# A change to a kernel

A Trainium2 kernel in raw Bass. Each change is traced through the code before it is run; then its result is given, and at the end why.

## The kernel

This version passes the check below. Parts that the changes do not touch are left out, as marked.

~~~python
import concourse.bass as bass
from concourse import mybir
from contextlib import ExitStack
F32, I32, BF16 = mybir.dt.float32, mybir.dt.int32, mybir.dt.bfloat16
ALU = mybir.AluOpType
ACT = mybir.ActivationFunctionType
AX = mybir.AxisListType
N, F, E = 12500, 128, 200000
H, HD, KINDS, EC = 4, 32, 3, 64
NP, NW, WB = 128, 98, 7
NWIN = NW // WB
NPAIR = NWIN // 2
NPAD = NP * NW
N_TAIL = N - NP * (NW - 1)
TE = 128
FULL, REM = E // TE, E % TE
HB = 16
NPASS = -(-(FULL + 1) // (2 * HB))
# ... lines 19 to 28 left out
RW = F + 2 * H
TW = F + H + KINDS * H
# ... lines 31 to 35 left out
BUCKETS, DUMMY, TENS, PACK = 100, 98, 10, 8
GROUP_TILES = 4
GROUP = GROUP_TILES * TE
NGROUP = NT * TE // GROUP + BUCKETS + 4
SUM_W = F + 2
# ... lines 41 to 43 left out
        self.sem, self.base = sem, 0
    def at(self, n):
        return self.base + n
    def close(self, n):
        self.base += n
# ... lines 49 to 59 left out
def build(nc, a, out, ctx):
    def sb(name, shape, dt=F32, at=ctx):
        return at.enter_context(nc.sbuf_tensor(name, shape, dt))
# ... lines 63 to 102 left out
    stored = [count(f"stored{s}") for s in range(2)]
    tab_stored = [count(f"tab_stored{s}") for s in range(2)]
    gathered = [count(f"gathered{s}") for s in range(4)]
    idx_ready = [count(f"idx_ready{s}") for s in range(4)]
    onehot_ready = [count(f"onehot_ready{s}") for s in range(2)]
    sums_ready = [count(f"sums_ready{s}") for s in range(2)]
    evacuated = [count(f"evacuated{s}") for s in range(2)]
    scattered = [count(f"scattered{k}") for k in range(SLOTS)]
    window_in = [count(f"window_in{s}") for s in range(2)]
    nodes_in = [count(f"nodes_in{k}") for k in range(NWIN)]
# ... lines 113 to 117 left out
    pause = count("pause")
    setup_dma = count("setup_dma")
# ... lines 120 to 192 left out
        def _(dve):
            nc.vector.memset(edge_i[:, 0, CHT:NCH, :], int(PAD_DST))
            nc.vector.memset(edge_i[:, 1, CHT:NCH, :], 0)
        @block.sync
        def _(sp):
            for t, s in loads:
                full = t[:, :] if len(t.shape) == 2 else t[:, :, :]
                sp.dma_start(full, s, allow_slow_non_contiguous=True).then_inc(setup_dma.sem, 16)
            setup_dma.close(16 * len(loads))
            sp.wait_ge(setup_dma.sem, setup_dma.at(0))
    with nc.Block() as block:
        @block.gpsimd
        def _(pool):
            for k in range(SLOTS):
                pool.dma_start(primed[4 + k:5 + k, :], zeros[0:1, 0:1]).then_inc(scattered[k].sem, 16)
            for k in scattered:
                k.close(16)
                pool.wait_ge(k.sem, k.at(0))
# ... lines 211 to 226 left out
        def _(act):
            act.wait_ge(c["dve_setup"].sem, c["dve_setup"].at(2))
            nc.scalar.activation(bn1_scale[:, :], bn1_shift[:, :], ACT.Sqrt)
            nc.scalar.activation(bn2_scale[:, :], bn2_shift[:, :], ACT.Sqrt).then_inc(c["act_setup"].sem, 1)
# ... lines 231 to 287 left out
        def _(pe):
            pe.wait_ge(c["dve_setup"].sem, c["dve_setup"].at(1))
            for k in range(NCH):
                for j, s in enumerate((edge_f[:, 0, k, :], edge_f[:, 1, k, :], ranks[:, k, :])):
                    n = 3 * k + j
                    if n >= 8:
                        pe.wait_ge(c["x_turned_out"].sem, c["x_turned_out"].at(n - 7))
                    nc.tensor.transpose(bank(n % 8)[:, 0:128], s, ident[:, :]).then_inc(c["pe_setup"].sem, 1)
        @block.sync
        def _(sp):
            sp.wait_ge(c["dve_setup"].sem, c["dve_setup"].at(2))
            sp.dma_start(keys.rearrange("(c p) k -> p c k", p=128), key_out[:, :, :]).then_inc(setup_dma.sem, 16)
            sp.dma_start(starts_d.rearrange("(c p) k -> p c k", p=128), marks[:, :, :]).then_inc(setup_dma.sem, 16)
            setup_dma.close(32)
            sp.wait_ge(setup_dma.sem, setup_dma.at(0))
# ... lines 303 to 358 left out
        def _(pe):
            pe.wait_ge(c["pool_setup"].sem, c["pool_setup"].at(1))
            for k in range(2):
                for q in range(4):
                    nc.tensor.matmul(bank(4 * k + q)[:, 0:WIDE], pick[:, k, :], dst_T[:, q * WIDE:(q + 1) * WIDE],
                                     start=True, stop=True).then_inc(c["pe_setup"].sem, 1)
            for q in range(4):
                pe.wait_ge(c["x_turned_out"].sem, c["x_turned_out"].at(q + 1))
                nc.tensor.matmul(bank(4 + q)[:, 0:WIDE], pick[:, 1, :], rank_T[:, q * WIDE:(q + 1) * WIDE],
                                 start=True, stop=True).then_inc(c["normed_turned"].sem, 1)
# ... lines 369 to 420 left out
    before = sb("before", [NP, NP], at=work)
# ... lines 422 to 430 left out
    with nc.Block() as block:
# ... lines 432 to 454 left out
        def _(act):
            with act.Fori(0, NPAIR) as i:
                for s in range(2):
                    for j in range(DVE_WINDOWS, WB):
                        w = bass.ds((2 * i + s) * WB + j, 1)
                        ins = nc.scalar.activation(bank(4, 4)[0:NP, 0:NT], first_bc[0:NP, :], ACT.Sign, bias=node_half[:, w],
                                                   scale=-1.0, accum_out=tiles_at[:, w]).then_inc(act_chain.sem, 1)
                        act.wait_ge(act_chain.sem, act_chain.at((2 * i + s) * (WB - DVE_WINDOWS) + j - DVE_WINDOWS + 1))
                    act.sem_inc(half_searched.sem, 1)
        @block.vector
        def _(dve):
# ... lines 466 to 508 left out
            def compare(i, s):
                n = 2 * i + s
                histogram(n)
                dve.wait_ge(gathered[s].sem, gathered[s].at(16 * WB * (i + 1)))
# ... lines 513 to 582 left out
        def _(sp):
            for n, k in enumerate((*stored, *tab_stored)):
                sp.dma_start(primed[n:n + 1, :], zeros[0:1, 0:1]).then_inc(k.sem, 16)
                k.close(16)
                sp.wait_ge(k.sem, k.at(0))
            sp.wait_ge(setup_dma.sem, setup_dma.at(0))
    with nc.Block() as block:
        @block.scalar
        def _(act):
            nc.scalar.activation(dinv[:, :], dinv[:, :], ACT.Sqrt)
# ... lines 593 to 610 left out
    def load_nodes(eng, tile, t, k, sem):
        if whole(t, k):
            eng.dma_start(tile, node_rows(t, k)).then_inc(sem, 16)
        else:
            first = k * WB * NP
            eng.dma_start(tile[:, 0:WB - 1, :], t[first:first + (WB - 1) * NP, :].rearrange("(w p) f -> p w f", p=NP)
                          ).then_inc(sem, 16)
            eng.dma_start(tile[0:N_TAIL, WB - 1, :], t[N - N_TAIL:N, :]).then_inc(sem, 16)
    def store_nodes(eng, t, k, tile, sem):
        if whole(t, k):
            eng.dma_start(node_rows(t, k), tile).then_inc(sem, 16)
        else:
            first = k * WB * NP
            eng.dma_start(t[first:first + (WB - 1) * NP, :].rearrange("(w p) f -> p w f", p=NP), tile[:, 0:WB - 1, :]
                          ).then_inc(sem, 16)
            eng.dma_start(t[N - N_TAIL:N, :], tile[0:N_TAIL, WB - 1, :]).then_inc(sem, 16)
    def moves(t, k):
        return 1 if whole(t, k) else 2
    def rows(t):
# ... lines 630 to 634 left out
    def node_table(kind, x_in, tab_in, tab_out):
        buf = ExitStack()
# ... lines 637 to 689 left out
            def _(dve):
                if messages:
                    nc.vector.memset(rows_in[:, NW - 1, :], 0.0).then_inc(c["dve_setup"].sem, 1)
        with nc.Block() as block:
            @block.sync
            def _(sp):
                if messages:
                    sp.wait_ge(c["dve_setup"].sem, c["dve_setup"].at(1))
                for k in range(NWIN):
                    load_nodes(sp, rows_in[:, columns(k), :], source, k, nodes_in[k].sem)
                if messages:
                    sp.wait_ge(c["gate_ready"].sem, c["gate_ready"].at(1))
                    for first in range(0, BUCKETS, 20):
                        _, at = nc.values_load_multi_w_load_instructions(
                            last_rows_i[0:1, first:first + 20], engines=(mybir.EngineType.SP,), min_val=0,
                            max_val=(NGROUP - 1) * GROUP)
# ... lines 706 to 732 left out
            def _(pe):
                def turn(k):
                    if messages:
                        pe.wait_ge(nodes_in[k].sem, nodes_in[k].at(16 * moves(source, k)))
# ... lines 737 to 796 left out
            def _(dve):
                def scaled(k):
                    dve.wait_ge(rows_in_sem[k].sem, rows_in_sem[k].at(16 * WB))
                    dve.wait_ge(nodes_in[k].sem, nodes_in[k].at(16 * moves(source, k)))
# ... lines 801 to 808 left out
                for k in range(NWIN):
# ... lines 810 to 815 left out
                    else:
# ... lines 817 to 820 left out
                        dve.sem_inc(c["table_out"].sem, 1)
# ... lines 822 to 836 left out
    def node_layer(kind, x_in, x_out, tab_in, tab_out, sums_in=None):
        buf = ExitStack()
# ... lines 839 to 868 left out
            def _(dve):
                if not whole(x_in, NWIN - 1):
                    nc.vector.memset(xb[:, NW - 1, :], 0.0).then_inc(c["dve_setup"].sem, 1)
        with nc.Block() as block:
            @block.sync
            def _(sp):
                def load_own(k):
                    load_nodes(sp, own[:, k % 2, :, :], tab_in, k, window_in[k % 2].sem)
                if not whole(x_in, NWIN - 1):
                    sp.wait_ge(c["dve_setup"].sem, c["dve_setup"].at(1))
                for k in range(NWIN):
                    load_nodes(sp, xb[:, columns(k), :], x_in, k, nodes_in[k].sem)
                    if k < 2 and has_own:
                        load_own(k)
                for k in range(NWIN):
# ... lines 884 to 890 left out
                    store_nodes(sp, x_out, k, nx[:, k % 2, :, :], stored[k % 2].sem)
# ... lines 892 to 894 left out
                for s in range(2):
                    sp.wait_ge(stored[s].sem, stored[s].at(16 * (NPAIR + s * (moves(x_out, NWIN - 1) - 1))))
                    if has_table:
                        sp.wait_ge(tab_stored[s].sem, tab_stored[s].at(16 * NPAIR))
            if has_agg:
                @block.gpsimd
                def _(pool):
                    for w in range(NW):
                        nc.gpsimd.indirect_dma_start(agg[:, w, :], None, run_rows,
                                                     bass.IndirectOffsetOnAxis(ap=node_row[:, w:w + 1], axis=0)
                                                     ).then_inc(rows_in_sem[w // WB].sem, 16)
                    if kind == "L2b":
                        for w in range(NW):
                            if w % WB == 0:
                                pool.wait_ge(c["table_out"].sem, c["table_out"].at(w // WB + 1))
                            nc.gpsimd.indirect_dma_start(kd_edge, bass.IndirectOffsetOnAxis(ap=spot[:, w:w + 1], axis=0),
                                                         kd_node[:, w, :], None).then_inc(gathered[2].sem, 16)
                        pool.wait_ge(gathered[2].sem, gathered[2].at(16 * NW))
            @block.tensor
            def _(pe):
                def update(k):
                    if kind == "L0":
                        pe.wait_ge(nodes_in[k].sem, nodes_in[k].at(16 * moves(x_in, k)))
# ... lines 918 to 967 left out
            def _(act):
# ... lines 969 to 985 left out
                for k in range(NWIN):
# ... lines 987 to 995 left out
                    act.wait_ge(stored[k % 2].sem, stored[k % 2].at(16 * (k // 2)))
# ... lines 997 to 1004 left out
            def _(dve):
                def update(k):
# ... lines 1007 to 1010 left out
                    if has_agg:
                        dve.wait_ge(nodes_in[k].sem, nodes_in[k].at(16 * moves(x_in, k)))
# ... lines 1013 to 1021 left out
                    if kind == "L1":
                        ch.link(nc.vector.tensor_tensor(now, by_window(degree, k), rows(m["nb2_rows"]), ALU.mult))
                        nc.vector.scalar_tensor_tensor(now, xk, 2.0, now, ALU.mult, ALU.add).then_inc(c["batch_done"].sem, 1)
                    if kind == "L2b":
                        dve.wait_ge(window_in[k % 2].sem, window_in[k % 2].at(16 * (k // 2 + 1)))
                        ch.link(nc.vector.tensor_tensor(now, agg_of(k), own[:, k % 2, :, :], ALU.add))
                        dve.sem_inc(c["agg_scaled"].sem, 1)
                        ch.link(nc.vector.tensor_tensor(now, now, by_window(dinv, k), ALU.mult))
                        ch.link(nc.vector.tensor_tensor(now, now, rows(m["gcn_b2_rows"]), ALU.add))
                        nc.vector.tensor_tensor(now, now, xk, ALU.add).then_inc(c["product_out"].sem, 1)
                    if kind == "L3":
# ... lines 1033 to 1036 left out
                        nc.vector.tensor_tensor(now, xk, rows(m["bout_rows"]), ALU.add).then_inc(c["batch_done"].sem, 1)
# ... lines 1038 to 1048 left out
                def add_product(k):
                    now = res_of(k)
                    dve.wait_ge(c["product"].sem, c["product"].at(k + 1))
                    if kind == "L0":
                        ins = nc.vector.tensor_tensor(now, pM, rows(m["b2_rows"]), ALU.add)
# ... lines 1054 to 1058 left out
                def norm(k):
                    ch = Chain(dve, norm_chain, per_norm, k)
                    now = res_of(k)
                    if kind in ("L0", "L2b"):
                        dve.wait_ge(c["activated"].sem, c["activated"].at(k + 1))
                        if kind == "L0":
                            dve.wait_ge(nodes_in[k].sem, nodes_in[k].at(16 * moves(x_in, k)))
# ... lines 1066 to 1080 left out
                def table(k):
# ... lines 1082 to 1084 left out
                    if kind == "L0":
                        ins = nc.vector.tensor_tensor(tk, pV, rows(m["nb1_rows"]), ALU.add)
# ... lines 1087 to 1105 left out
        for k in range(NWIN):
            nodes_in[k].close(16 * moves(x_in, k))
# ... lines 1108 to 1111 left out
        if kind == "L2b":
            gathered[2].close(16 * NW)
        for s in range(2):
            if has_own:
                window_in[s].close(16 * NPAIR)
            stored[s].close(16 * (NPAIR + s * (moves(x_out, NWIN - 1) - 1)))
            tab_stored[s].close(16 * NPAIR * has_table)
        ran = ["variance", "deviation", "scaled", "normed"]
        ran += {"L0": ["x_turned", "x_turned_out", "agg_scaled", "activated", "exponent"], "L1": ["batch_done"],
                "L2b": ["activated", "agg_scaled"], "L3": ["batch_done", "exponent", "exponent_out", "agg_scaled"]}[kind]
        ran += ["agg_turned", "agg_turned_out", "product"] * has_product + ["product_out"]
        ran += ["normed_turned", "normed_turned_out", "table_product", "table_out"] * has_table
        for k in ran:
            c[k].close(n)
        update_chain.close(per_update * n)
        norm_chain.close(per_norm * n)
    GT, GROUPS = 4, NT // 4
    UT = 8
    def wait(eng, semaphore, n):
        if not isinstance(n, int) or n > 0:
            eng.wait_ge(semaphore.sem, semaphore.at(n))
    run_view = runs.rearrange("(r t) f -> r t f", t=NT)
    def halves(i, s):
        return bass.ds((2 * i + s) * HB, HB)
    def edge_pass(name, tab_in):
        buf = ExitStack()
        got = sb(name + "_got", [TE, 4, UT, F], at=buf)
        onehot = sb(name + "_onehot", [TE, 4, UT, TE], at=buf)
        sums = sb(name + "_sums", [TE, 2, HB, F], at=buf)
# ... lines 1141 to 1160 stand in the diff
                    n = 4 * i + v
                    wait(dve, sums_ready[0], 2 * n - 6)
                    dve.sem_inc(pause.sem, 1)
                    tiles = bass.ds(n * UT, UT)
                    nc.vector.tensor_copy(idx4[:, v, :], src_T[:, tiles]).then_inc(idx_ready[v].sem, 1)
                    nc.vector.tensor_copy(onehot[:, v, :, TE - 1], in_last[:, tiles])
                    nc.vector.tensor_copy(rank4[:, v, :], rank_T[:, tiles]).then_inc(dve_chain.sem, 1)
                    dve.wait_ge(dve_chain.sem, dve_chain.at(n + 1))
                    nc.vector.tensor_tensor(onehot[:, v, :, 0:TE - 1],
                                            numbers[:, 0:TE - 1].unsqueeze(1).to_broadcast([TE, UT, TE - 1]),
                                            rank4[:, v, :].unsqueeze(2).to_broadcast([TE, UT, TE - 1]), ALU.is_equal
                                            ).then_inc(onehot_ready[0].sem, 1)
                for v in range(4):
                    unit(0, v)
                with dve.Fori(1, NPASS) as i:
                    for v in range(4):
# ... lines 1177 to 1197 stand in the diff
                    for v in range(4):
                        s = v // 2
                        if v % 2 == 0:
                            act.wait_ge(stored[s].sem, stored[s].at(16 * i))
                        for q in range(2):
                            act.wait_ge(sums_ready[0].sem, sums_ready[0].at(2 * (4 * i + v) + q + 1))
# ... lines 1204 to 1220 stand in the diff
        for s in range(2):
            stored[s].close(16 * NPASS)
        dve_chain.close(4 * NPASS)
        buf.close()
    def source_pass(sums_in, from_one):
        buf = ExitStack()
        rows_in = sb("rows_in", [TE, 4, UT, F], at=buf)
        onehot = sb("s_onehot", [TE, 4, UT, TE], BF16, at=buf)
        of_bucket = sb("of_bucket", [TE, 4, UT, BUCKETS], BF16, at=buf)
        up_to = sb("up_to", [TE, TE], BF16, at=buf)
        ones_b = sb("ones_b", [TE, TE], BF16, at=buf)
        ident_b = sb("ident_b", [TE, TE], BF16, at=buf)
        pick_last = sb("pick_last", [TE, TE], at=buf)
        turned_hot = sb("turned_hot", [TE, 2, 4, TE], at=buf)
        to_send = sb("to_send", [TE, 4, UT, AW], at=buf)
        picked = sb("s_picked", [TE, 2, 4, BUCKETS], at=buf)
        pos = sb("pos", [TE, 4, UT], at=buf)
        pos_i = sb("pos_i", [TE, 4, UT], I32, at=buf)
        rank4 = sb("s_rank", [TE, 4, UT], at=buf)
        hi4 = sb("s_hi", [TE, 4, UT], at=buf)
        hot_ready, of_ready = onehot_ready
        cum_ready, cum_read, carry_ready = c["ea_turned"], c["ea_out"], c["hid_ready"]
        rows_ready, rows_out = sums_ready[0], evacuated[0]
        rows_loaded = nodes_in[0:4]
# ... lines 1245 to 1258 left out
            def _(dve):
                nc.vector.tensor_copy(ident_b[:, :], ident[:, :])
        def cum(q):
            return bank(q)[:, 0:4 * BUCKETS].rearrange("p (t b) -> p t b", b=BUCKETS)
        with nc.Block() as block:
            @block.sync
            def _(sp):
                def unit(i, v):
                    n = 4 * i + v
                    wait(sp, rows_ready, 2 * n - 6)
                    sp.sem_inc(pause.sem, 1)
                    _, places = nc.values_load_multi_w_load_instructions(
                        tile_place[0:1, bass.ds(n * UT, UT)], engines=(mybir.EngineType.SP,), min_val=0, max_val=N)
                    for t, at in enumerate(places):
                        sp.dma_start(rows_in[:, v, t, :], by_run[bass.ds(at, TE), :]).then_inc(rows_loaded[v].sem, 16)
                for v in range(4):
                    unit(0, v)
                with sp.Fori(1, NPASS) as i:
                    for v in range(4):
                        unit(i, v)
            @block.vector
            def _(dve):
                PER = 5
                def unit(i, v):
                    n = 4 * i + v
                    ch = Chain(dve, dve_chain, PER, n)
                    tiles = bass.ds(n * UT, UT)
                    nc.vector.tensor_copy(hi4[:, v, :], hi_T[:, tiles])
                    ch.link(nc.vector.tensor_copy(rank4[:, v, :], rank_T[:, tiles]))
# ... lines 1288 to 1292 left out
                    dve.sem_inc(pause.sem, 1)
# ... lines 1294 to 1298 left out
                    dve.sem_inc(pause.sem, 1)
                    for q in range(2):
                        dve.wait_ge(carry_ready.sem, carry_ready.at(2 * n + q + 1))
                        dve.sem_inc(pause.sem, 1)
                        nc.vector.tensor_tensor(picked[:, q, :, :], cum(q), of_bucket[:, v, 4 * q:4 * q + 4, :], ALU.mult
                                                ).then_inc(cum_read.sem, 1)
                    for q in range(2):
                        dve.wait_ge(cum_read.sem, cum_read.at(2 * n + q + 1))
                        dve.sem_inc(pause.sem, 1)
                        ch.link(nc.vector.tensor_reduce(pos[:, v, 4 * q:4 * q + 4], picked[:, q, :, :], AX.X, ALU.add))
                    dve.wait_ge(scattered[v].sem, scattered[v].at(16 * UT * i))
                    dve.sem_inc(pause.sem, 1)
                    ch.link(nc.vector.tensor_copy(to_send[:, v, :, F], lo_T[:, tiles]))
                    ch.link(nc.vector.tensor_copy(pos_i[:, v, :], pos[:, v, :]))
                    dve.sem_inc(idx_ready[v].sem, 1)
                    assert ch.n == PER
                for v in range(4):
                    unit(0, v)
                with dve.Fori(1, NPASS) as i:
                    for v in range(4):
                        unit(i, v)
                dve_chain.close(PER * 4 * NPASS)
            @block.tensor
            def _(pe):
                def unit(i, v):
                    n = 4 * i + v
                    pe.wait_ge(of_ready.sem, of_ready.at(n + 1))
                    pe.sem_inc(pause.sem, 1)
                    for q in range(2):
                        wait(pe, cum_read, 2 * n + q - 1)
                        pe.wait_ge(carry_ready.sem, carry_ready.at(2 * n + q))
                        pe.sem_inc(pause.sem, 1)
# ... lines 1331 to 1337 left out
                    for q in range(2):
                        wait(pe, counts_out, 2 * n + q - 1)
                        pe.sem_inc(pause.sem, 1)
# ... lines 1341 to 1345 left out
                    for q in range(2):
                        pe.wait_ge(counts_out.sem, counts_out.at(2 * n + q + 1))
                        wait(pe, rows_out, 2 * n + q - 1)
                        pe.sem_inc(pause.sem, 1)
# ... lines 1350 to 1353 left out
                for v in range(4):
                    unit(0, v)
                with pe.Fori(1, NPASS) as i:
                    for v in range(4):
                        unit(i, v)
            @block.scalar
            def _(act):
                def unit(i, v):
# ... lines 1362 to 1375 left out
                for v in range(4):
                    unit(0, v)
                with act.Fori(1, NPASS) as i:
                    for v in range(4):
                        unit(i, v)
            @block.gpsimd
            def _(pool):
# ... lines 1383 to 1385 left out
                with pool.Fori(0, NPASS) as i:
                    for v in range(4):
                        pool.wait_ge(idx_ready[v].sem, idx_ready[v].at(i + 1))
                        pool.wait_ge(rows_out.sem, rows_out.at(2 * (4 * i + v) + 2))
                        pool.sem_inc(pause.sem, 1)
                        for t in range(UT):
                            nc.gpsimd.indirect_dma_start(by_source, bass.IndirectOffsetOnAxis(ap=pos_i[:, v, t:t + 1], axis=0),
# ... lines 1393 to 1395 left out
        for v in range(4):
            scattered[v].close(16 * UT * NPASS)
            rows_loaded[v].close(16 * UT * NPASS)
            idx_ready[v].close(NPASS)
# ... lines 1400 to 1404 left out
    def source_sums(sums_in, from_one):
        buf = ExitStack()
# ... lines 1407 to 1413 left out
        hot_ready, sum_ready, sum_read = onehot_ready[0], sums_ready[0], evacuated[0]
        rows_loaded = nodes_in[0:RINGS]
# ... lines 1416 to 1420 left out
            def _(dve):
                nc.vector.tensor_copy(numbers, from_one[:, :])
        with nc.Block() as block:
            @block.sync
            def _(sp):
                def unit(i, v):
                    n = RINGS * i + v
                    wait(sp, sum_ready, n - RINGS + 1)
                    sp.dma_start(rows_in[:, v, :, :], group_rows[:, bass.ds(n * GU, GU), :]).then_inc(rows_loaded[v].sem, 16)
                for v in range(RINGS):
                    unit(0, v)
                with sp.Fori(1, LAPS) as i:
                    for v in range(RINGS):
                        unit(i, v)
            @block.vector
            def _(dve):
                def compare(i, v):
# ... lines 1438 to 1440 left out
                    dve.sem_inc(pause.sem, 1)
# ... lines 1442 to 1447 left out
                with dve.Fori(1, LAPS) as i:
# ... lines 1449 to 1451 left out
            def _(act):
                def unit(i, v):
                    n = RINGS * i + v
                    act.wait_ge(sum_ready.sem, sum_ready.at(n + 1))
                    wait(act, added, GU * (n - 1))
                    nc.scalar.activation(part[:, v % 2, :, :].rearrange("p (b g) f -> p b (g f)", g=2),
                                         bank(2 * (v % 2), 2).rearrange("p (b f) -> p b f", b=2)[:, :, 0:2 * SUM_W], ACT.Copy
                                         ).then_inc(sum_read.sem, 1)
# ... lines 1460 to 1465 left out
            def _(pool):
                def add(n, parity):
                    _, at = nc.values_load_multi_w_load_instructions(
                        sum_at[0:1, bass.ds(n * GU, GU)], engines=(mybir.EngineType.Pool,), min_val=0,
                        max_val=(BUCKETS - 1) * SUM_W)
                    pool.wait_ge(sum_read.sem, sum_read.at(n + 1))
                    pool.sem_inc(pause.sem, 1)
                    for g in range(GU):
# ... lines 1474 to 1476 left out
                        pool.sem_inc(pause.sem, 1)
# ... lines 1478 to 1481 left out
            def _(pe):
                def unit(i, v):
# ... lines 1484 to 1486 left out
                    pe.sem_inc(pause.sem, 1)
# ... lines 1488 to 1504 left out
    def border_pass(name):
        buf = ExitStack()
# ... lines 1507 to 1513 left out
        with nc.Block() as block:
            @block.sync
            def _(sp):
                sp.dma_start(lasts[:, :, :], last_rows).then_inc(window_in[0].sem, 16)
                sp.dma_start(firsts[:, :, :], first_rows).then_inc(loaded[0].sem, 16)
                sp.wait_ge(c["residual"].sem, c["residual"].at(1))
                sp.dma_start(first_rows, firsts[:, :, :]).then_inc(stored[0].sem, 16)
                sp.wait_ge(stored[0].sem, stored[0].at(16))
            @block.tensor
            def _(pe):
                pe.wait_ge(window_in[0].sem, window_in[0].at(16))
                for k in range(BC):
                    ins = nc.tensor.transpose(bank(k // 4)[:, (k % 4) * BP:(k % 4 + 1) * BP], lasts[:, k, :], ident[0:BP, 0:BP])
                ins.then_inc(c["x_turned"].sem, 1)
                pe.wait_ge(c["normed"].sem, c["normed"].at(1))
                for k in range(BC):
                    ins = nc.tensor.transpose(bank(4 + k // 4)[0:BP, (k % 4) * F:(k % 4 + 1) * F],
                                              carried[:, k * BP:(k + 1) * BP], ident[:, :])
                ins.then_inc(c["normed_turned"].sem, 1)
# ... lines 1533 to 1556 left out
    def message_pass(tab_in):
        buf = ExitStack()
# ... lines 1559 to 1568 left out
            def _(dve):
                nc.vector.memset(time_f[:, CHT:NCH, :], 0.0)
        with nc.Block() as block:
            @block.sync
            def _(sp):
# ... lines 1574 to 1579 left out
                sp.dma_start(time_parts.rearrange("k (c p e) -> p k c e", p=128, e=TE)[:, 0, :, :], time_b[:, 0, :, :]).then_inc(stored[0].sem, 16)
                sp.dma_start(time_parts.rearrange("k (c p e) -> p k c e", p=128, e=TE)[:, 1, :, :], time_b[:, 1, :, :]).then_inc(stored[0].sem, 16)
                sp.dma_start(time_parts.rearrange("k (c p e) -> p k c e", p=128, e=TE)[:, 2, :, :], time_b[:, 2, :, :]).then_inc(stored[0].sem, 16)
                sp.dma_start(wt_parts.rearrange("k f -> (k f)").unsqueeze(0), wt_b[:, :, :].rearrange("p k f -> p (k f)")).then_inc(stored[0].sem, 16)
                sp.wait_ge(stored[0].sem, stored[0].at(64))
# ... lines 1585 to 1604 left out
        got = sb("m_got", [TE, 4, UT, F], at=buf)
        onehot = sb("m_onehot", [TE, 8, GT, TE], at=buf)
        sums = sb("m_sums", [TE, 8, GT, F], at=buf)
# ... lines 1608 to 1613 left out
        idx4 = sb("idx4", [TE, 4, UT], I32, at=buf)
# ... lines 1615 to 1633 left out
        with nc.Block() as block:
            @block.gpsimd
            def _(pool):
                with pool.Fori(0, NPASS) as i:
                    for v in range(4):
                        pool.wait_ge(idx_ready[v].sem, idx_ready[v].at(i + 1))
                        pool.sem_inc(pause.sem, 1)
                        for t in range(UT):
                            nc.gpsimd.indirect_dma_start(got[:, v, t, :], None, tab_in, bass.IndirectOffsetOnAxis(
                                ap=idx4[:, v, t:t + 1], axis=0)).then_inc(gathered[v].sem, 16)
            @block.tensor
            def _(pe):
                def step(i, u):
                    if there(i, u, 4):
# ... lines 1648 to 1650 left out
                        wait(pe, evacuated[0], g - 1)
# ... lines 1652 to 1654 left out
                        ins.then_inc(sums_ready[0].sem, 1)
# ... lines 1656 to 1675 left out
                    if there(i, u, 0):
                        g, r = group(i, u, 0)
                        s = r // 4
                        if r % 4 == 0:
                            pe.wait_ge(loaded[s].sem, loaded[s].at(32 * (i + 1)))
                            if isinstance(i, int) and i == LAST and s == 1:
                                pe.wait_ge(setup_dma.sem, setup_dma.at(16))
                        wait(pe, c["ea_out"], g)
                        pe.sem_inc(pause.sem, 1)
# ... lines 1685 to 1692 left out
            def _(act):
                def step(i, u):
                    if there(i, u, 4):
                        g, r = group(i, u, 4)
                        if r % 4 == 0:
                            s = r // 4
                            act.wait_ge(stored[s].sem, stored[s].at(16 * ((i if u >= 4 else i - 1))))
                        wait(act, sums_ready[0], g + 1)
                        nc.scalar.activation(sums[:, r, :, :].rearrange("p t f -> p (t f)"), bank(5 + r % 2), ACT.Copy
                                             ).then_inc(evacuated[0].sem, 1)
# ... lines 1703 to 1721 left out
            def _(dve):
                def numbers(i, v, unit):
                    wait(dve, sums_ready[0], 2 * unit - 6)
                    dve.sem_inc(pause.sem, 1)
                    nc.vector.tensor_copy(idx4[:, v, :], src_T[:, bass.ds(unit * UT, UT)]).then_inc(idx_ready[v].sem, 1)
                def step(i, u):
                    if u % 2 == 0 and there(i, u, 0):
                        unit = 4 * i + u // 2
                        if not (isinstance(unit, int) and unit + 1 >= 4 * NPASS):
                            numbers(i, (u // 2 + 1) % 4, unit + 1)
                    if u % 2 == 0 and there(i, u, 2):
                        unit = 4 * i + (u - 2) // 2
                        wait(dve, onehot_ready[0], 2 * unit - 6)
                        dve.sem_inc(pause.sem, 1)
# ... lines 1736 to 1738 left out
                        dve.wait_ge(dve_chain.sem, dve_chain.at(unit + 1))
                    if there(i, u, 3):
                        g, r = group(i, u, 3)
                        if r % 2 == 0:
                            dve.wait_ge(gathered[r // 2].sem, gathered[r // 2].at(16 * UT * ((i + 1) if u >= 3 else i)))
# ... lines 1744 to 1746 left out
                    if there(i, u, 2):
# ... lines 1748 to 1753 left out
                        wait(dve, sums_ready[0], g - 7)
# ... lines 1755 to 1767 left out
            def _(sp):
                def load(i, s):
                    h = 2 * i + s
                    wait(sp, c["gate_ready"], 4 * h - 4)
                    if isinstance(h, int) and h == 2 * NPASS - 1:
# ... lines 1773 to 1775 left out
                        sp.dma_start(ea[0:REM, s, whole, :], attr[FULL * TE:E, :]).then_inc(setup_dma.sem, 16)
# ... lines 1777 to 1781 left out
                def store(i, s):
                    h = 2 * i + s
                    sp.wait_ge(evacuated[0].sem, evacuated[0].at(4 * (h + 1)))
                    sp.dma_start(run_view[:, bass.ds(h * HB, HB), :], sums[:, 4 * s:4 * s + 4, :, :].rearrange("p g t f -> p (g t) f")
                                 ).then_inc(stored[s].sem, 16)
# ... lines 1787 to 1801 left out
                for s in range(2):
                    sp.wait_ge(stored[s].sem, stored[s].at(16 * NPASS))
# ... lines 1804 to 1819 left out
    def attention_setup():
        kd_T = sb("kd_T", [TE, H, NT], at=att)
        kind_T = sb("kind_T", [TE, KINDS, NT], at=att)
        buf = ExitStack()
# ... lines 1824 to 1831 left out
        with nc.Block() as block:
            @block.vector
            def _(dve):
                nc.vector.memset(type_i[:, CHT:NCH, :], 0).then_inc(c["dve_setup"].sem, 1)
                ch = Chain(dve, dve_chain)
                dve.wait_ge(loaded[0].sem, loaded[0].at(16))
                ch.link(nc.vector.tensor_scalar(key_in[:, :], key_in[:, :], float(N - 1), None, ALU.min))
                nc.vector.tensor_copy(first_i[:, :], key_in[:, :])
                dve_chain.close(ch.n)
            @block.sync
            def _(sp):
                sp.dma_start(key_in[:, :].unsqueeze(2), keys.rearrange("(c p) k -> p c k", p=128)[:, :, 0:1],
                             allow_slow_non_contiguous=True).then_inc(loaded[0].sem, 16)
                sp.dma_start(keep[:, :, :], starts_d.rearrange("(c p) k -> p c k", p=128)).then_inc(setup_dma.sem, 16)
                sp.dma_start(kd_rows.rearrange("(w p) h -> p w h", p=NP), kd_node[:, :, :]).then_inc(setup_dma.sem, 16)
# ... lines 1847 to 1849 left out
                sp.dma_start(type_i[:, 0:CHT, :], v[0:whole].rearrange("(c p e) -> p c e", c=CHT, p=128)).then_inc(setup_dma.sem, 16)
                sp.dma_start(type_i[0:CHR, CHT, :], v[whole:whole + rest].rearrange("(p e) -> p e", e=TE)).then_inc(setup_dma.sem, 16)
                sp.dma_start(type_i[CHR:CHR + 1, CHT, 0:REM], v[FULL * TE:E].rearrange("(p e) -> p e", p=1)).then_inc(setup_dma.sem, 16)
                setup_dma.close(80)
                sp.wait_ge(setup_dma.sem, setup_dma.at(0))
        c["dve_setup"].close(1)
        loaded[0].close(16)
        with nc.Block() as block:
            @block.gpsimd
            def _(pool):
                for k in range(NCH):
                    nc.gpsimd.indirect_dma_start(first_kd[:, k, :], None, kd_rows, bass.IndirectOffsetOnAxis(
                        ap=first_i[:, k:k + 1], axis=0)).then_inc(gathered[0].sem, 16)
                pool.wait_ge(gathered[0].sem, gathered[0].at(16 * NCH))
            @block.vector
            def _(dve):
                ch = Chain(dve, dve_chain)
                ch.link(nc.vector.tensor_copy(type_f[:, :, :], type_i[:, :, :]))
                nc.vector.tensor_scalar(keep[:, :, :], keep[:, :, :], 1.0 / FAR, 1.0, ALU.mult, ALU.add
                                        ).then_inc(c["dve_setup"].sem, 1)
                dve_chain.close(ch.n)
            @block.sync
            def _(sp):
                sp.dma_start(natural[:, :, :, :], kd_edge[0:NCH * TE * TE, :].rearrange("(c p e) h -> p c e h", p=128, e=TE)
                             ).then_inc(loaded[0].sem, 16)
                sp.wait_ge(loaded[0].sem, loaded[0].at(16))
# ... lines 1876 to 1900 left out
            def _(pe):
                for k in range(NCH):
                    s = k % 2
                    pe.wait_ge(c["normed"].sem, c["normed"].at(k + 1))
                    wait(pe, c["x_turned_out"], k - 1)
                    for h in range(H):
                        nc.tensor.transpose(bank(2 * s)[:, h * TE:(h + 1) * TE], held_kd[:, s, h, :], ident[:, :])
                    nc.tensor.transpose(bank(2 * s + 1)[:, 0:TE], type_f[:, k, :], ident[:, :]).then_inc(c["x_turned"].sem, 1)
# ... lines 1909 to 1912 left out
    def attention_pass(kd_T, kind_T):
        buf = ExitStack()
        HT = H * HB
        got = sb("a_got", [TE, 3, HB, TW], at=buf)
# ... lines 1917 to 1919 left out
        sums = sb("a_sums", [TE, 2, HB, RW], at=buf)
# ... lines 1921 to 1932 left out
        TRIPS = 2 * NPASS // 6
# ... lines 1934 to 1939 left out
        with nc.Block() as block:
            @block.gpsimd
            def _(pool):
                def half(n, u, lap3, lap2):
                    g = u % 3
                    pool.wait_ge(idx_ready[g].sem, idx_ready[g].at(lap3 + 1))
                    pool.sem_inc(pause.sem, 1)
                    for t in range(HB):
                        nc.gpsimd.indirect_dma_start(got[:, g, t, :], None, table3, bass.IndirectOffsetOnAxis(
                            ap=idx3[:, g, t:t + 1], axis=0)).then_inc(gathered[g].sem, 16)
                drive(pool, half)
            @block.vector
            def _(dve):
# ... lines 1953 to 1957 left out
                def half(n, u, lap3, lap2):
                    s, g = u % 2, u % 3
                    tiles = bass.ds(n * HB, HB)
# ... lines 1961 to 2077 left out
        buf = ExitStack()
# ... lines 2079 to 2103 left out
            def _(pool):
                ch = Chain(pool, pool_chain)
                ch.link(nc.gpsimd.memset(head_of[:, :], 1.0))
                ch.link(nc.gpsimd.affine_select(out=head_of[:, :], in_=head_of[:, :], compare_op=ALU.is_ge, fill=0.0, base=0,
                                                pattern=[[1, F]], channel_multiplier=-HD))
                ch.link(nc.gpsimd.affine_select(out=head_of[:, :], in_=head_of[:, :], compare_op=ALU.is_gt, fill=0.0, base=HD,
                                                pattern=[[-1, F]], channel_multiplier=HD))
                pool_chain.close(ch.n)
            @block.sync
            def _(sp):
                sp.dma_start(lasts[:, :, :], last_rows).then_inc(window_in[0].sem, 16)
                sp.wait_ge(window_in[0].sem, window_in[0].at(16))
                sp.dma_start(firsts[:, :, :], first_rows).then_inc(loaded[0].sem, 16)
                sp.wait_ge(loaded[0].sem, loaded[0].at(16))
# ... lines 2118 to 2122 left out
                def _(pe):
                    for first_bank, wide, f0, _ in pieces:
                        for k in range(BC):
                            ins = nc.tensor.transpose(bank(first_bank + k // 4)[0:wide, (k % 4) * BP:(k % 4 + 1) * BP],
                                                      lasts[:, k, f0:f0 + wide], ident[0:BP, 0:BP])
                        ins.then_inc(c["x_turned"].sem, 1)
                @block.vector
                def _(dve):
                    for n, (first_bank, wide, f0, dest) in enumerate(pieces):
                        dve.wait_ge(c["x_turned"].sem, c["x_turned"].at(n + 1))
                        nc.vector.memset(dest[:, 0:1], 0.0)
                        for k in range(4):
                            w = min(4 * BP, NT - k * 4 * BP)
                            nc.vector.tensor_copy(dest[:, 1 + k * 4 * BP:1 + k * 4 * BP + w], bank(first_bank + k)[0:wide, 0:w])
# ... lines 2137 to 2169 left out
            def _(act):
                act.wait_ge(c["exponent"].sem, c["exponent"].at(1))
                nc.scalar.activation(alpha[:, :], alpha[:, :], ACT.Exp)
                nc.scalar.activation(beta[:, :], beta[:, :], ACT.Exp).then_inc(c["exponent_out"].sem, 1)
            @block.tensor
            def _(pe):
                pe.wait_ge(c["normed"].sem, c["normed"].at(1))
                for k, s_ in enumerate((alpha, beta)):
                    for q in range(4):
                        nc.tensor.matmul(bank(4 * k + q)[:, 0:WIDE], head_of[:, :], s_[:, q * WIDE:(q + 1) * WIDE],
                                         start=True, stop=True).then_inc(c["product"].sem, 1)
# ... lines 2181 to 2184 left out
            def _(pe):
                for k in range(BC):
                    nc.tensor.transpose(bank(k // 4)[0:BP, (k % 4) * F:(k % 4 + 1) * F], carried[:, k * BP:(k + 1) * BP], ident[:, :])
                    nc.tensor.transpose(bank(4)[0:BP, k * H:(k + 1) * H], carried_d[:, k * BP:(k + 1) * BP], ident[0:H, 0:H])
                    ins = nc.tensor.transpose(bank(5)[0:BP, k * H:(k + 1) * H], carried_m[:, 1 + k * BP:1 + (k + 1) * BP], ident[0:H, 0:H])
                ins.then_inc(c["x_turned"].sem, 1)
# ... lines 2191 to 2215 left out
            def _(act):
                act.wait_ge(c["exponent"].sem, c["exponent"].at(1))
                nc.scalar.activation(own_f[:, :, :], own_f[:, :, :], ACT.Exp)
                nc.scalar.activation(carry_f[:, :, :], carry_f[:, :, :], ACT.Exp).then_inc(c["exponent_out"].sem, 1)
            @block.sync
            def _(sp):
                sp.wait_ge(c["residual"].sem, c["residual"].at(1))
                sp.dma_start(first_rows, firsts[:, :, :]).then_inc(stored[0].sem, 16)
                sp.wait_ge(stored[0].sem, stored[0].at(16))
# ... lines 2225 to 2266 left out
~~~

## The check

Each version is built for the chip and then run in the instruction-level simulator with its race detector on. The run must end, and the outputs must be finite and agree with the reference within bounds. A version can fail by a data race, a semaphore race, a deadlock, NaN or inf, wrong values, a read of memory that it has not written, or a refusal by the build. The simulator fills memory that was never written with NaN and refuses most reads of bytes that still belong to an earlier tile.

## Change 1, to the kernel above

~~~diff
--- before.py
+++ after.py
@@ -1141,20 +1141,38 @@
         idx4 = sb(name + "_idx", [TE, 4, UT], I32, at=buf)
         rank4 = sb(name + "_rank", [TE, 4, UT], at=buf)
         numbers = bank(7)[:, 0:TE]
+        TRIPS, PART = NPASS // 2, TE // 8
+        by_row = sb(name + "_by_row", [TE, 2, F], at=buf)
+        row_src = sb(name + "_row_src", [1, TRIPS, TE], I32, at=buf)
+        row_in = nodes_in[4:12]
         with nc.Block() as block:
             @block.vector
             def _(dve):
                 nc.vector.tensor_copy(numbers, iota_run[:, :])
+            @block.sync
+            def _(sp):
+                for j in range(TRIPS):
+                    first = (4 * (2 * j + 2) + 3) * UT * TE
+                    sp.dma_start(row_src[0:1, j, :], a["src"][first:first + TE].rearrange("(o e) -> o e", o=1)
+                                 ).then_inc(setup_dma.sem, 16)
+                setup_dma.close(16 * TRIPS)
+                sp.wait_ge(setup_dma.sem, setup_dma.at(0))
         with nc.Block() as block:
             @block.gpsimd
             def _(pool):
-                with pool.Fori(0, NPASS) as i:
+                def unit(i, v, first=0):
+                    pool.wait_ge(idx_ready[v].sem, idx_ready[v].at(i + 1))
+                    pool.sem_inc(pause.sem, 1)
+                    for t in range(first, UT):
+                        nc.gpsimd.indirect_dma_start(got[:, v, t, :], None, tab_in, bass.IndirectOffsetOnAxis(
+                            ap=idx4[:, v, t:t + 1], axis=0)).then_inc(gathered[v].sem, 16)
+                for v in range(4):
+                    unit(0, v)
+                with pool.Fori(0, TRIPS) as j:
                     for v in range(4):
-                        pool.wait_ge(idx_ready[v].sem, idx_ready[v].at(i + 1))
-                        pool.sem_inc(pause.sem, 1)
-                        for t in range(UT):
-                            nc.gpsimd.indirect_dma_start(got[:, v, t, :], None, tab_in, bass.IndirectOffsetOnAxis(
-                                ap=idx4[:, v, t:t + 1], axis=0)).then_inc(gathered[v].sem, 16)
+                        unit(2 * j + 1, v)
+                    for v in range(4):
+                        unit(2 * j + 2, v, int(v == 3))
             @block.vector
             def _(dve):
                 def unit(i, v):
@@ -1177,21 +1195,29 @@
                         unit(i, v)
             @block.tensor
             def _(pe):
-                def unit(i, v):
+                def unit(i, v, rows, tiles, slot=None):
                     n = 4 * i + v
                     pe.wait_ge(onehot_ready[0].sem, onehot_ready[0].at(n + 1))
-                    pe.wait_ge(gathered[v].sem, gathered[v].at(16 * UT * (i + 1)))
+                    pe.wait_ge(gathered[v].sem, gathered[v].at(16 * tiles))
+                    if rows is not None:
+                        for q in range(4):
+                            pe.wait_ge(row_in[4 * slot + q].sem, row_in[4 * slot + q].at(32 * PART * (rows + 1)))
                     wait(pe, evacuated[0], 2 * n - 2)
                     for t in range(UT):
+                        tile = by_row[:, slot, :] if rows is not None and t == 0 else got[:, v, t, :]
                         ins = nc.tensor.matmul(bank(2 * (v % 2) + t // 4)[:, (t % 4) * F:(t % 4 + 1) * F], onehot[:, v, t, :],
-                                               got[:, v, t, :], start=True, stop=True)
+                                               tile, start=True, stop=True)
                         if t % 4 == 3:
                             ins.then_inc(sums_ready[0].sem, 1)
                 for v in range(4):
-                    unit(0, v)
-                with pe.Fori(1, NPASS) as i:
-                    for v in range(4):
-                        unit(i, v)
+                    unit(0, v, None, UT)
+                with pe.Fori(0, TRIPS // 2) as j:
+                    for h in range(2):
+                        r = 2 * j + h
+                        for v in range(4):
+                            unit(2 * r + 1, v, None, 15 * r + 2 * UT if v == 3 else 16 * r + 2 * UT)
+                        for v in range(4):
+                            unit(2 * r + 2, v, j if v == 3 else None, 15 * r + 3 * UT - 1 if v == 3 else 16 * r + 3 * UT, h)
             @block.scalar
             def _(act):
                 with act.Fori(0, NPASS) as i:
@@ -1204,17 +1230,33 @@
                             first = (v % 2) * UT + 4 * q
                             nc.scalar.activation(sums[:, s, first:first + 4, :].rearrange("p t f -> p (t f)"),
                                                  bank(2 * (v % 2) + q), ACT.Copy).then_inc(evacuated[0].sem, 1)
+                        if v % 2:
+                            act.wait_ge(evacuated[0].sem, evacuated[0].at(4 * (2 * i + s + 1)))
+                            act.dma_start(run_view[:, halves(i, s), :], sums[:, s, :, :]).then_inc(stored[s].sem, 16)
+                for s in range(2):
+                    act.wait_ge(stored[s].sem, stored[s].at(16 * NPASS))
             @block.sync
             def _(sp):
-                with sp.Fori(0, NPASS) as i:
-                    for s in range(2):
-                        sp.wait_ge(evacuated[0].sem, evacuated[0].at(4 * (2 * i + s + 1)))
-                        sp.dma_start(run_view[:, halves(i, s), :], sums[:, s, :, :]).then_inc(stored[s].sem, 16)
-                for s in range(2):
-                    sp.wait_ge(stored[s].sem, stored[s].at(16 * NPASS))
+                def tile(j, slot):
+                    for q in range(8):
+                        _, nodes = nc.values_load_multi_w_load_instructions(
+                            row_src[0:1, j, q * PART:(q + 1) * PART].rearrange("o a e -> o (a e)"),
+                            engines=(mybir.EngineType.SP,), min_val=0, max_val=N - 1)
+                        for e, node in enumerate(nodes):
+                            p = q * PART + e
+                            sp.dma_start(by_row[p:p + 1, slot, :], tab_in[bass.ds(node, 1), :]).then_inc(row_in[4 * slot + q // 2].sem, 16)
+                for h in range(2):
+                    tile(slice(h, h + 1), h)
+                with sp.Fori(1, TRIPS // 2) as j:
+                    for h in range(2):
+                        r = 2 * j + h
+                        sp.wait_ge(sums_ready[0].sem, sums_ready[0].at(2 * (4 * (2 * r - 2) + 4)))
+                        tile(bass.ds(r, 1), h)
         for v in range(4):
             idx_ready[v].close(NPASS)
-            gathered[v].close(16 * UT * NPASS)
+            gathered[v].close(16 * (UT * NPASS - (TRIPS if v == 3 else 0)))
+        for q in range(8):
+            row_in[q].close(16 * PART * TRIPS)
         onehot_ready[0].close(4 * NPASS)
         sums_ready[0].close(8 * NPASS)
         evacuated[0].close(8 * NPASS)
~~~

### Trace

1. The diff, in order.
- Names: TRIPS, PART, SBUF tiles `by_row` [128,2,128] fp32 and `row_src` [1,TRIPS,128] I32; `row_in = nodes_in[4:12]`.
- First Block: SP loads slices of `a["src"]` into `row_src` on `setup_dma`.
- Pool: `unit` with `first`, which skips tile 0 of slot 3 on even passes from 2 on; `gathered[3]` shrinks.
- PE: counts passed as `tiles`, waits on `row_in`, `by_row` as the moving operand for t=0.
- ACT: takes over the `run_view` stores and the `stored` waits.
- SP: loads row numbers into registers and issues one DMA per row into `by_row`.
- Closings: `gathered`, `row_in`.

2. Constants. FULL = 200000//128 = 1562, REM = 64, NPASS = ceil(1563/32) = 49, TRIPS = 24, PART = 16. Pass 0, then 24 pairs (1,2)…(47,48), gives 49 passes. PE and SP run TRIPS//2 = 12 trips of two rows, so 24 rows. NWIN is 14, so `nodes_in[4:12]` holds eight semaphores. No pass is dropped.

3. Does `row_src` name the right edges? Row j serves pass i = 2j+2, v = 3, t = 0, which is tile 8·(4i+3). `first` is that tile times 128: j=0 gives 11·1024 = 11264; j=23 gives 195·1024 = 199680, ending at 199808, below 200000. `idx4` is copied from `src_T[:, n*UT…]`, so the matching column is tile 8n. The construction of `src_T` is left out; the printed transposes of `edge_f` and the natural `(c p e)` layout of other edge data are consistent with edge order. The key and dtype of `a["src"]` are on left-out lines too.

4. Who writes `row_src` before it is read? 24 DMAs of +16 each; SP closes by 384 and waits `setup_dma.at(0)`, the full total, inside the first Block. SP itself reads it in the next Block. The DMA page of the Trainium skill says only the full count means all data landed; that is what is waited for.

5. Pool counts on `gathered[3]`. Pass 0 issues 8, an odd pass 8, an even pass 7. After pass 2r+1: 8+15r+8 = 15r+16; code has `15 * r + 2 * UT`. After 2r+2: 15r+23; code has `15 * r + 3 * UT - 1`. r=0: 16, 23. r=11: 181, 188. r=23: 361, 368. Closing: 392−24 = 368. For other v: 16r+16 and 16r+24, at r=23 384 and 392; closing 392. All agree.

6. Can a later lap's gathers fill an earlier wait? Pool starts unit n after `idx_ready[v]`, which DVE raises after `sums_ready[0]` reaches 2n−6 = 2(n−4)+2, the end of unit n−4. The earlier PE wait has then passed. The same wait protects `idx4` and `got`. Slot `got[:,3,0,:]` is skipped on even passes, and PE takes `by_row` there, so no stale tile is read.

7. `row_in` counts. Each tile issues 8 q's of 16 DMAs; q//2 puts 32 DMAs, hence 512, on each of four semaphores. PE waits `32 * PART * (rows + 1)` = 512(j+1) on all four. j=0: 512; j=5: 3072; j=11: 6144. Closing 16·16·24 = 6144. Slot 0 uses semaphores 0–3, slot 1 uses 4–7; twelve tiles each. HWDGE posts partial counts early, but each wait asks for everything issued on that semaphore so far.

8. Can SP overwrite `by_row` while PE reads it, or raise `row_in` before PE has waited? Row r reuses the slot of row r−2, read in pass 2(r−2)+2 = 2r−2, v=3, unit n = 4(2r−2)+3. Its last increment makes `sums_ready` 2(n+1) = 2(4(2r−2)+4), exactly SP's wait. r=2: 24, unit 11. r=23: 2(176+4) = 360, unit 179. That increment sits on t=7; the TensorE page states that matmuls complete in program order, so t=0 has finished. The lap is ordered with both the read and the wait.

9. Operands of the row DMAs. Source `tab_in[bass.ds(node,1), :]` is one row of F, as the indirect gathers take; destination is one partition, 512 bytes. Values are bounded to N−1. SP plain DMAs are legal HWDGE. `tab_in` is only read here. Sixteen values are live per load, under the 20 of the table code, though here within a Fori.

10. Could the view `row_src[0:1, j, q*PART:(q+1)*PART].rearrange("o a e -> o (a e)")` be refused? The slices leave strides 128 for a and 1 for e, with e of 16; merging them needs a to have size 1, which both `slice(h,h+1)` and `bass.ds(r,1)` give. A single-size dim is geometrically mergeable; the library's treatment is not printed, so a residual build risk remains.

11. Matmul operand: `by_row[:, slot, :]` is [128,128] fp32 like `got[:,v,t,:]`, with `slot` the Python int h. It goes to the same PSUM columns, so banks 0–3 and their `evacuated` wait are unchanged.

12. ACT stores. After v=1 of pass i, evacuations total 8i+4 = 4(2i+1); after v=3, 8i+8 = 4(2i+2). The wait `4 * (2 * i + s + 1)` matches and is met by ACT's own completed copies, so the DMA sees landed sums. Before refilling half s, ACT waits `stored[s]` at 16i, all stores of prior passes. The removed SP waits reappear on ACT as 16·49, and the close is unchanged.

13. Deadlock? SP fills rows 0 and 1 unconditionally; row 2 needs unit 11, which needs row 0 only. Each further row needs an older row. ACT waits on its own copies and an older store. SP ends without a completion wait, but PE's last waits cover all 24 rows. No cycle appears.

14. Space: `by_row` adds 1024 bytes and `row_src` 24·128·4 = 12288 per partition. The visible edge tiles were three of 16384 bytes; `node_layer` and `message_pass` visibly hold more. The total cannot be formed, but pressure looks low.

15. Forecast: the riskiest new access is the refill of `by_row`, closed by `sp.wait_ge(sums_ready[0].sem, sums_ready[0].at(2 * (4 * (2 * r - 2) + 4)))`. Counts and closings agree at first, middle and last trips. The remaining risk is a builder refusal of the sliced view or registers. A pass is expected.

Verdict before the run: it passes the check (chance of passing: 77 in 100).

### Result

The version passed the check. It also gave the right result on a Trainium2 chip.

## Why change 1 passed

A near version failed with a semaphore race:

~~~text
SemaphoreRace: PE (I-12842) waits for semaphore $130 nodes_in4 >= 304, which can be met by SP (I-13313) (incremented it to 64), SP (I-13318) (incremented it to 80), SP (I-13323) (incremented it to 96), SP (I-13328) (incremented it to 112), SP (I-13333) (incremented it to 128), SP (I-13338) (incremented it to 144), SP (I-13343) (incremented it to 160), SP (I-13348) (incremented it to 176), SP (I-13353) (incremented it to 192), SP (I-13358) (incremented it to 208), SP (I-13363) (incremented it to 224), SP (I-13368) (incremented it to 240), SP (I-13373) (incremented it to 256), SP (I-13378) (incremented it to 272), SP (I-13383) (incremented it to 288), SP (I-13388) (incremented it to 304) and a [cut]
~~~

From that version to this one:

~~~diff
--- before.py
+++ after.py
@@ -1196,11 +1196,11 @@
             @block.tensor
             def _(pe):
-                def unit(i, v, rows, fewer, slot=None):
+                def unit(i, v, rows, tiles, slot=None):
                     n = 4 * i + v
                     pe.wait_ge(onehot_ready[0].sem, onehot_ready[0].at(n + 1))
-                    pe.wait_ge(gathered[v].sem, gathered[v].at(16 * (UT * (i + 1) - fewer)))
+                    pe.wait_ge(gathered[v].sem, gathered[v].at(16 * tiles))
                     if rows is not None:
-                        for q in range(8):
-                            pe.wait_ge(row_in[q].sem, row_in[q].at(16 * PART * (rows + 1)))
+                        for q in range(4):
+                            pe.wait_ge(row_in[4 * slot + q].sem, row_in[4 * slot + q].at(32 * PART * (rows + 1)))
                     wait(pe, evacuated[0], 2 * n - 2)
                     for t in range(UT):
@@ -1211,12 +1211,12 @@
                             ins.then_inc(sums_ready[0].sem, 1)
                 for v in range(4):
-                    unit(0, v, None, 0)
+                    unit(0, v, None, UT)
                 with pe.Fori(0, TRIPS // 2) as j:
                     for h in range(2):
                         r = 2 * j + h
                         for v in range(4):
-                            unit(2 * r + 1, v, None, r if v == 3 else 0)
+                            unit(2 * r + 1, v, None, 15 * r + 2 * UT if v == 3 else 16 * r + 2 * UT)
                         for v in range(4):
-                            unit(2 * r + 2, v, r if v == 3 else None, r + 1 if v == 3 else 0, h)
+                            unit(2 * r + 2, v, j if v == 3 else None, 15 * r + 3 * UT - 1 if v == 3 else 16 * r + 3 * UT, h)
             @block.scalar
             def _(act):
@@ -1245,5 +1245,5 @@
                         for e, node in enumerate(nodes):
                             p = q * PART + e
-                            sp.dma_start(by_row[p:p + 1, slot, :], tab_in[bass.ds(node, 1), :]).then_inc(row_in[q].sem, 16)
+                            sp.dma_start(by_row[p:p + 1, slot, :], tab_in[bass.ds(node, 1), :]).then_inc(row_in[4 * slot + q // 2].sem, 16)
                 for h in range(2):
                     tile(slice(h, h + 1), h)
~~~

The easiest place to break was the completion count for `by_row`. SP issues rows 0 and 1 with no wait, so both slots can be in flight together. The rule comes from the DMA page of the Trainium skill: two in-flight DMAs sharing a semaphore can fill each other's count, and completion is not FIFO per issuing engine.

In the near version both slots raised `row_in[q]`, and PE waited for `16 * PART * (rows + 1)`. The message shows 64 to 304 in steps of 16, which is 16 increments and 256 in all, so the base is 48 and the wait is that of row 0. Row 1's 16 DMAs raise the same semaphore and could meet it. The list is cut, so row 1 as the other source is likely rather than named.

Now `row_in[4 * slot + q // 2]` gives each slot its own four semaphores, and PE waits for `32 * PART * (rows + 1)` with `j` as the lap. A slot's next lap starts only after `sums_ready[0].at(2 * (4 * (2 * r - 2) + 4))`, which follows PE's wait on the earlier lap. So each wait asks for everything issued on its semaphore. The `tiles` rewrite gives the same counts as `fewer`: 15r + 16 and 15r + 23.

The trace in hindsight. The forecast was right. Steps 7 and 8 decided it together: separate semaphores per slot at 512 a lap, and a refill held until the earlier lap's matmuls are counted (24 for row 2, 360 for row 23).

Step 2, "PE and SP run TRIPS//2 = 12 trips", is wrong for SP: its Fori runs 11 trips after two rows issued before it; the 24 rows stand.

Step 6, "is skipped on even passes", is wrong for pass 0, where `unit(0, v)` gathers all 8 tiles; PE reads `got` there too.

Step 3 rested on left-out lines for `src_T` and `a["src"]`, step 10 on a guess about the view, step 14 on an unformed space total. The pass settles these three for the build and simulator; the chip run also gave the right result.

To carry over. When several DMAs fill two buffer slots ahead of a reader that waits for each slot on its own, check that each slot has its own semaphores, or that one slot's increments are ordered after the other's, and that a slot's next lap is issued only after the reader has passed its wait for the earlier one, or after the increments that this wait counts.
